# A change to a kernel

A Trainium2 kernel in raw Bass. Each change is traced through the code before it is run; then its result is given, and at the end why.

## The inputs

From the reference program:

~~~python
kernel_name = 'mk_flamingo_gated_d4_seqx_r4_5fc337'
~~~

The reference program's inputs, by name, type and shape:

~~~text
x: float32 [4, 512, 512]
ctx_512: float32 [4, 512, 128]
g_xattn: float32 [4]
g_ffn: float32 [4]
L0_xattn_W_k: float32 [128, 128]
L0_xattn_b_k: float32 [128]
L0_xattn_ln_gamma: float32 [512]
L0_xattn_ln_beta: float32 [512]
L0_ffn_W_syn: float32 [2048, 512]
L0_ffn_b_syn: float32 [2048]
L0_ffn_W_out: float32 [512, 2048]
L0_ffn_b_out: float32 [512]
L0_ffn_gamma: float32 [512]
L0_ffn_beta: float32 [512]
L1_xattn_Wq: float32 [128, 128]
L1_xattn_Wk: float32 [128, 128]
L1_xattn_gamma_raw: float32 []
L1_ffn_weight: float32 [512, 512]
L1_ffn_scale_weight: float32 [512]
L1_ffn_bias: float32 [512]
L2_xattn_Wq: float32 [2048, 512]
L2_xattn_w_kc_q: float32 [16, 128, 384]
L2_xattn_w_kc_kv: float32 [16, 128, 128]
L2_xattn_W_qr: float32 [16, 384, 64]
L2_xattn_W_kr: float32 [16, 128, 64]
L2_xattn_Wo: float32 [512, 2048]
L2_ffn_select_weight: float32 [8, 512, 8]
L2_ffn_select_mean_diff: float32 [8, 512]
L2_ffn_imp_center: float32 [8]
L2_ffn_imp_slope: float32 [8]
L2_ffn_lora_update: float32 [8, 512, 8]
L2_ffn_lora_degen: float32 [8, 512, 8]
L2_ffn_bias_w: float32 [8, 512]
L2_ffn_debias_w: float32 [8, 512]
L3_xattn_Wq: float32 [512, 512]
L3_xattn_Wkv_expand: float32 [1024, 128]
L3_xattn_Wout: float32 [512, 512]
L3_ffn_gate_w: float32 [2, 512]
L3_ffn_w_gate: float32 [2, 2048, 512]
L3_ffn_w_up: float32 [2, 2048, 512]
L3_ffn_w_down: float32 [2, 512, 2048]
~~~

## The kernel

This version passes the check below. Parts that the changes do not touch are left out, as marked.

~~~python
import math
from contextlib import ExitStack
import numpy as np
import concourse.bass as bass
from concourse import mybir
F32 = mybir.dt.float32
F32R = mybir.dt.float32r
I32 = mybir.dt.int32
ALU = mybir.AluOpType
ACT = mybir.ActivationFunctionType
AX = mybir.AxisListType
P = 128
B, S, D, DC = 4, 512, 512, 128
TILES = B * S // P
TB = S // P
C = D // P
HID = 2048
HC = HID // P
# ... lines 19 to 27 left out
class InOrder:
    def __init__(self, eng, sem):
        self.eng, self.sem, self.base, self.n = eng, sem, 0, 0
    def __call__(self, instruction):
        self.n += 1
        instruction.then_inc(self.sem, 1)
        self.eng.wait_ge(self.sem, self.base + self.n)
    def later(self, instruction):
        self.n += 1
        instruction.then_inc(self.sem, 1)
    def enter(self, i, per):
        outer = (self.base, self.n)
        self.base, self.n = self.base + self.n + i * per, 0
# ... lines 41 to 43 left out
        self.base, self.n = outer[0], outer[1] + turns * per
def program(nc, inp, out, stages=8):
    ctx = ExitStack()
    with ctx:
        sems = {}
        def sem(name):
            if name not in sems:
                sems[name] = ctx.enter_context(nc.semaphore(name))
            return sems[name]
        def sb(name, shape, dt=F32, where=ctx):
            return where.enter_context(nc.sbuf_tensor(name, shape, dt))
        ps = ctx.enter_context(nc.psum_tensor("ps", [P, 8, BANK], F32))
        X_rows = sb("X_rows", [P, TILES, ROW])
        X = X_rows[:, :, 0:D]
        tg = sb("tg", [P, 8])
# ... lines 59 to 68 left out
        def mm3(pe, o, l_hi, l_lo, r_hi, r_lo, start, stop):
            pe.matmul(o, l_hi, r_hi, start=start, stop=False)
            pe.matmul(o, l_hi, r_lo, start=False, stop=False)
            return pe.matmul(o, l_lo, r_hi, start=False, stop=stop)
        def plain(eng):
            eng.sem_inc(sem("plain"), 1)
        def end_stage(eng, n):
            eng.drain().then_inc(sem("stage_done"), 1)
            eng.wait_ge(sem("stage_done"), 4 * (n + 1))
# ... lines 78 to 149 left out
        stack = {}
        def mem(stage):
            stack[stage] = ExitStack()
            return lambda name, shape, dt=F32: sb(name, shape, dt, stack[stage])
        m = mem("A")
        b_raw_syn, b_raw_out = m("b_raw_syn", [P, C * HID]), m("b_raw_out", [P, C * HID])
        a_ctxT = m("a_ctxT", [P, B * S])
        a_ctx_hi, a_ctx_lo = m("a_ctx_hi", [P, B * S], F32R), m("a_ctx_lo", [P, B * S], F32R)
        a_wk = m("a_wk", [P, DC])
        a_wk_hi, a_wk_lo = m("a_wk_hi", [P, DC], F32R), m("a_wk_lo", [P, DC], F32R)
# ... lines 160 to 163 left out
        a_kv_hi, a_kv_lo = m("a_kv_hi", [P, 2, TB, DC], F32R), m("a_kv_lo", [P, 2, TB, DC], F32R)
# ... lines 165 to 167 left out
        b_tmp = m("b_tmp", [P, 2, HID], mybir.dt.bfloat16)
        b_abs_junk = m("b_abs_junk", [P, HID // 2])
        stack["A"].close()
# ... lines 171 to 179 stand in the diff
        b_st = m("b_st", [P, 16])
        b_tk = m("b_tk", [P, 6, TB])
        b_top, b_edge = m("b_top", [P, TB]), m("b_edge", [P, TB])
        b_ln = m("b_ln", [P, 3, 2, TB])
        stack["B"].close()
        b_weights = [w[:, :, :].rearrange("p a n -> p (a n)") for w in (b_tsyn, b_tout)]
        b_raw = [w[:, :] for w in (b_raw_syn, b_raw_out)]
        b_out = xn[:, 3, :]
        def b_y(n):
            return xn[:, 0 if n >= TILES - TB and n % 2 else 2, :]
# ... lines 190 to 195 stand in the diff
        c_x = m("c_x", [P, 4, TILES])
        c_junks = m("c_junks", [P, TILES, S], mybir.dt.bfloat16)
        c_junk = [c_junks[:, j, :] for j in range(TILES)]
# ... lines 199 to 215 stand in the diff
        d_w_hi, d_w_lo = m("d_w_hi", [P, C, D], F32R), m("d_w_lo", [P, C, D], F32R)
        d_rows = m("d_rows", [P, 2, D])
        stack["D"].close()
        m = mem("E")
        e_xs = m("e_xs", [P, 2, 2, 2, S], F32R)
        e_qkw = m("e_qkw", [P, 2, 2, E_QKW], F32R)
        e_g = m("e_g", [P, 2, 2, 2 * D], F32R)
        e_ctx = m("e_ctx", [P, TB, DC])
        e_cos, e_sin = m("e_cos", [P, TB, DC]), m("e_sin", [P, TB, DC])
        e_rot = m("e_rot", [P, TB, DC])
        e_kvr = m("e_kvr", [P, TB, DC])
        e_kvr_hi, e_kvr_lo = m("e_kvr_hi", [P, TB, DC], F32R), m("e_kvr_lo", [P, TB, DC], F32R)
# ... lines 228 to 301 left out
        def _(sp):
            sp.dma_start(X[:, 0:TB, :], inp["x"][:, 0:TB, :]).then_inc(sem("x_in"), 16)
            sp.dma_start(tg[:, 0:4], inp["g_xattn"].partition_broadcast(P)).then_inc(sem("tg_in"), 16)
            sp.dma_start(tg[:, 4:8], inp["g_ffn"].partition_broadcast(P)).then_inc(sem("tg_in"), 16)
            for dst, src in ((a_ctxT[:, :], inp["ctxT"]), (a_wk[:, :], inp["l0_wkT"])):
                sp.dma_start(dst, src).then_inc(sem("a_in"), 16)
            for dst, src in ((a_bk[:, :], inp["l0_bk"]), (a_gamma[:, :], inp["l0_gamma"].partition_broadcast(P)),
                             (a_beta[:, :], inp["l0_beta"].partition_broadcast(P))):
                sp.dma_start(dst, src).then_inc(sem("a_rows_in"), 16)
            for i in range(1, B):
                sp.wait_ge(sem("x_in"), 16 * i)
                sp.dma_start(X[:, i * TB:(i + 1) * TB, :], inp["x"][:, i * TB:(i + 1) * TB, :]).then_inc(sem("x_in"), 16)
            if stages > 1:
                for w, src in enumerate((inp["wsynT"], inp["woutT"])):
                    sp.dma_start(b_raw[w], src).then_inc(sem(f"b_in{w}"), 16)
                for dst, src in ((b_rows[:, 0, :], inp["ffn_gamma"]), (b_rows[:, 1, :], inp["ffn_beta"])):
                    sp.dma_start(dst, src.partition_broadcast(P)).then_inc(sem("b_rows_in"), 16)
                sp.wait_ge(sem("stage_done"), 4)
# ... lines 320 to 327 stand in the diff
                    sp.dma_start(w_blob[:, n % 2, :, :], inp["l2_heads"][n]).then_inc(sem(f"e_blob_in{n % 2}"), 16)
                    sp.dma_start(w_wkr[:, n % 2, :], inp["l2_wkr"][n]).then_inc(sem(f"e_blob_in{n % 2}"), 16)
                def c_pair_store(n):
                    sp.wait_ge(sem("e_mg"), 4 * (n + 1))
                    sp.wait_ge(sem("e_pair_made"), n + 1)
# ... lines 333 to 338 stand in the diff
                    c_pair_store(n)
                    if n + 2 < E_PAIRS:
                        c_blob_load(n + 2)
            if stages > 3:
                sp.wait_ge(sem("stage_done"), 12)
                for dst, src in ((d_w[:, :, :], inp["l1_wT"]), (d_rows[:, 0, :], inp["l1_scale"].partition_broadcast(P)),
                                 (d_rows[:, 1, :], inp["l1_bias"].partition_broadcast(P))):
                    sp.dma_start(dst, src).then_inc(sem("stage_in"), 16)
            if stages > 4:
                sp.wait_ge(sem("stage_done"), 16)
                sp.dma_start(e_ctx[:, :, :], inp["ctx"][0]).then_inc(sem("e_ctx_in"), 16)
                sp.dma_start(e_cos[:, :, :], inp["cos"]).then_inc(sem("e_tables"), 16)
                sp.dma_start(e_sin[:, :, :], inp["sin"]).then_inc(sem("e_tables"), 16)
# ... lines 352 to 362 left out
                for d in range(B * E_PAIRS):
# ... lines 364 to 382 left out
                    if d % E_PAIRS == 2 and d + E_PAIRS < B * E_PAIRS:
                        sp.wait_ge(sem("e_kvr"), d // E_PAIRS + 1)
                        sp.dma_start(e_ctx[:, :, :], inp["ctx"][d // E_PAIRS + 1]).then_inc(sem("e_ctx_in"), 16)
                e_g_load(B * E_PAIRS - 1)
            if stages > 5:
                sp.wait_ge(sem("stage_done"), 20)
                for dst, src in ((f_w[:, :, :], inp["l2_fw"]), (f_q[:, :, :], inp["l2_fq"]), (f_d[:, :], inp["l2_fd"]),
# ... lines 390 to 392 left out
                    sp.dma_start(dst, src).then_inc(sem("stage_in"), 16)
            if stages > 6:
                sp.wait_ge(sem("stage_done"), 24)
                for n, src in enumerate(("l3_wqT", "l3_woT", "l3_wkvT")):
                    sp.wait_ge(sem("g_raw_used"), n)
                    sp.dma_start(g_w if n < 2 else g_w[:, 0:2, :].rearrange("p a n -> p (a n)"), inp[src]).then_inc(sem("g_in"), 16)
                def g_ctx_load(i):
# ... lines 400 to 403 left out
                    sp.dma_start(g_ctxT[:, i % 2, :], inp["ctxT"][:, i * S:(i + 1) * S]).then_inc(sem("g_ctx_in"), 16)
                for i in range(B - 1):
                    g_ctx_load(i)
                for u, (kind, g, m_, bank) in enumerate(G_UNITS):
                    if u == G_INDEX["q", C - 1, 1]:
                        g_ctx_load(B - 1)
                    if kind == "k" or (kind == "q" and m_ == 1):
                        src, dst = {"q": ((g_q_hi, g_q_hi, g_q_lo), g_q3), "k": ((g_k_hi, g_k_lo, g_k_hi), g_k3)}[kind]
# ... lines 412 to 420 left out
            if stages > 7:
                sp.wait_ge(sem("stage_done"), 28)
                for e in range(2):
                    sp.dma_start(h_gw[:, e, :], inp["l3_gate"][e].partition_broadcast(P)).then_inc(sem("h_route_in"), 16)
                sp.dma_start(h_const[:, :], inp["route"]).then_inc(sem("h_route_in"), 16)
                def h_load(n, chunk):
# ... lines 427 to 429 left out
                    sp.dma_start(h_w[:, u, 0:2 * D], inp["l3_blob"][chunk, :, 0:2 * D]).then_inc(sem(f"h_gu_in{u}"), 16)
                    if n >= 2:
                        sp.wait_ge(sem("h_d_lo"), n - 1)
                    sp.dma_start(h_w[:, u, 2 * D:], inp["l3_blob"][chunk, :, 2 * D:]).then_inc(sem(f"h_d_in{u}"), 16)
# ... lines 434 to 439 left out
                first = [sp.value_load(h_go[0:1, s:s + 1], min_val=0, max_val=HC) for s in range(H_SLOTS)]
# ... lines 441 to 453 left out
        def _(pool):
# ... lines 455 to 472 left out
            if stages > 1:
                low, even, odd, cand, cnt, take = (b_tk[:, q, :] for q in range(6))
# ... lines 475 to 487 left out
                def b_round_pool(i, r):
                    now, then = (odd, even) if r % 2 else (even, odd)
                    for g in (2, 0, 3, 1):
                        q = slice(g, g + 1)
                        pool.wait_ge(sem(f"search_cnt{g}"), ROUNDS * i + r + 1)
                        if g == 1 and b_shared(i, r):
                            k(pool.tensor_scalar(take[:, q], cnt[:, q], float(HID - 2 * SYN_K), now[:, q], ALU.is_le, ALU.mult))
                        else:
                            enough = float(SYN_K if g < 2 else 2 * SYN_K - HID)
# ... lines 497 to 502 left out
                for i in range(B):
                    b_begin_pool(i)
                    for r in range(ROUNDS):
                        b_round_pool(i, r)
                        p = r // 2
                        if r % 2 == 0:
                            if p == 1 and i + 1 < B:
                                b_ln_pool(i + 1)
                            if i and p in (3, 5, 7, 9):
# ... lines 512 to 521 stand in the diff
                with pool.Fori(0, B) as i:
                    norm_pool(pool, "d", i)
                end_stage(pool, 3)
            if stages > 4:
                def e_rope_pool(i, part):
                    hd = DC // 2
                    if part == 0:
# ... lines 529 to 533 left out
                        k(pool.tensor_tensor(e_rot[:, :, 0:hd], e_ctx[:, :, hd:DC], e_sin[:, :, 0:hd], ALU.mult))
                    if part == 1:
                        k(pool.tensor_tensor(e_rot[:, :, hd:DC], e_ctx[:, :, 0:hd], e_sin[:, :, hd:DC], ALU.mult))
# ... lines 537 to 612 left out
        def _(act):
            act.wait_ge(sem("tg_in"), 32)
            act.activation(tg[:, :], tg[:, :], ACT.Tanh).then_inc(sem("tg"), 1)
            act.wait_ge(sem("a_in"), 32)
            act.activation(a_ctx_hi[:, :], a_ctxT[:, :], ACT.Copy).then_inc(sem("weights_hi"), 1)
            act.activation(a_wk_hi[:, :], a_wk[:, :], ACT.Copy).then_inc(sem("weights_hi"), 1)
# ... lines 619 to 676 left out
            if stages > 1:
                cand, cnt = b_tk[:, 3, :], b_tk[:, 4, :]
                def b_xn_scalar(i, t):
                    act.wait_ge(sem("b_ln"), i + 1)
                    act.activation(xn[:, t % 2, :], X[:, i * TB + t, :], ACT.Identity, bias=b_ln[:, i % 3, 1, t:t + 1],
                                   scale=b_ln[:, i % 3, 0, t:t + 1]).then_inc(sem("ln_xn"), 1)
# ... lines 683 to 686 left out
                def b_hidden_scalar(i, j, q):
                    n = (i * TB + j) * 4 + q
                    act.wait_ge(sem("b_hT_ps"), n + 1)
                    if n >= 2:
                        act.wait_ge(sem("b_hT_used"), n - 1)
                    act.activation(xT_hi[:, :, (2 + q % 2) * P:(3 + q % 2) * P], ps[:, q % 2, :].rearrange("p (c t) -> p c t", c=4), ACT.Copy)\
                        .then_inc(sem("b_hT_hi"), 1)
                def b_rest_scalar(i, j):
# ... lines 695 to 697 left out
                    act.activation(b_y(n), X[:, n, :], ACT.Identity, bias=b_ln[:, i % 3, 1, j:j + 1], scale=b_ln[:, i % 3, 0, j:j + 1])\
                        .then_inc(sem("b_rest"), 1)
                def b_count_scalar(i, r, g):
# ... lines 701 to 706 stand in the diff
                    b_turned_scalar(0, t)
                    if t + 2 < TB:
                        b_xn_scalar(0, t + 2)
                for i in range(B):
                    for p in range(ROUNDS // 2):
# ... lines 712 to 718 left out
                        if i + 1 < B:
                            for t in range(TB):
                                if p == B_XN[t]:
# ... lines 722 to 727 stand in the diff
                            b_count_scalar(i, 2 * p + 1, 1)
                for j in range(TB):
                    for q in range(4):
# ... lines 731 to 759 stand in the diff
                    for j in range(g * TB, (g + 1) * TB):
                        act.activation(c_junk[j], c_sim[:, j, :], ACT.Sign, bias=cand[:, j:j + 1], accum_out=cnt[:, j:j + 1])\
                            .then_inc(sem(f"search_cnt{g}"), 1)
# ... lines 763 to 765 left out
                def c_wkr_scalar(d):
# ... lines 767 to 769 left out
                    act.activation(w_qkw[:, d % 2, 0, C * P:E_QKW], w_wkr[:, d % 2, :], ACT.Copy).then_inc(sem("e_wkr_hi"), 1)
                def c_qkw_scalar(n):
                    d, u = divmod(n, 2)
# ... lines 773 to 775 left out
                    act.activation(w_qkw[:, d % 2, 0, 0:C * P].rearrange("p (c n) -> p c n", c=C)[:, :, u * E_R:(u + 1) * E_R],
# ... lines 777 to 793 left out
            if stages > 3:
# ... lines 795 to 801 left out
                act.activation(d_w_hi[:, :, :], d_w[:, :, :], ACT.Copy).then_inc(sem("weights_hi"), 1)
# ... lines 803 to 865 left out
            if stages > 5:
# ... lines 867 to 877 left out
                act.wait_ge(sem("stage_in"), 192)
                act.activation(f_w_hi[:, :, :], f_w[:, :, :], ACT.Copy).then_inc(sem("weights_hi"), 1)
                act.activation(f_d_hi[:, :], f_d[:, :], ACT.Copy).then_inc(sem("weights_hi"), 1)
                f_squares_scalar(0)
                for i in range(B):
                    act.wait_ge(sem("f_z"), i + 1)
                    act.activation(f_g[:, 1, :, :], f_g[:, 0, :, :], ACT.Exp, scale=-1.0).then_inc(sem("f_e"), 1)
# ... lines 885 to 891 left out
            if stages > 6:
                for n, dst in enumerate((g_wq_hi, g_wo_hi)):
                    act.wait_ge(sem("g_in"), 16 * (n + 1))
                    act.activation(dst[:, :, :], g_w, ACT.Copy).then_inc(sem("weights_hi"), 1)
                act.wait_ge(sem("g_in"), 48)
                act.activation(g_wkv_hi[:, :], g_w[:, 0:2, :].rearrange("p a n -> p (a n)"), ACT.Copy).then_inc(sem("weights_hi"), 1)
                act.wait_ge(sem("g_mask"), 1)
                act.activation(g_mask_b[:, :], g_mask[:, :], ACT.Copy).then_inc(sem("weights_hi"), 1)
                act.activation(g_ident_b[:, :], ident[:, :], ACT.Copy).then_inc(sem("weights_hi"), 1)
# ... lines 901 to 903 left out
                def g_unit_scalar(u):
# ... lines 905 to 911 left out
                    if kind == "q":
                        if g and not m_:
                            act.wait_ge(sem("g_q3"), G_STACKED * g)
                        act.activation(g_q_hi[:, G_HALF[m_]], ps[:, bank, 0:S // 2], ACT.Copy, scale=G_SCALE).then_inc(sem("g_unit_hi"), 1)
# ... lines 916 to 953 left out
            if stages > 7:
# ... lines 955 to 977 left out
                act.activation(h_r[:, 5, :], h_r[:, 4, :], ACT.Exp).then_inc(sem("h_e"), 1)
# ... lines 979 to 994 left out
        def _(dve):
# ... lines 996 to 998 left out
            def var_vector():
                dve.wait_ge(k.sem, k.base + k.n)
                for j in range(TB):
                    k.later(dve.bn_aggr(ln_mv[:, j, :], ln_stats[:, j, :]))
                dve.wait_ge(k.sem, k.base + k.n)
# ... lines 1004 to 1012 left out
            dve.wait_ge(sem("weights_hi"), HI_BEFORE["a"] + 2)
# ... lines 1014 to 1020 left out
            dve.sem_inc(sem("weights"), 1)
# ... lines 1022 to 1044 left out
            def a_norm_vector(n):
# ... lines 1046 to 1049 left out
                dve.tensor_reduce(st[:, 9:10], sim, AX.X, ALU.max, negate=True).then_inc(sem("a_max"), 1)
# ... lines 1051 to 1061 left out
            dve.wait_ge(sem("tg"), 1)
            dve.wait_ge(sem("a_rows_in"), 48)
            a_stats_vector(0)
            for n in range(TILES):
# ... lines 1066 to 1086 left out
                if n == 3:
                    dve.wait_ge(sem("b_in0"), 16)
                    dve.tensor_reduce(b_abs[:, 0:1], b_raw[0], AX.X, ALU.add, apply_absolute_value=True).then_inc(sem("b_abs0"), 1)
# ... lines 1090 to 1104 left out
            if stages > 1:
                low, even, odd, cand, cnt, take = (b_tk[:, q, :] for q in range(6))
# ... lines 1107 to 1119 left out
                def b_z_vector(i, t, quarters):
                    for q in quarters:
                        dve.wait_ge(sem("b_z_ps"), (i * TB + t) * 4 + q + 1)
                        dve.scalar_tensor_tensor(b_z[:, i % 2, t, q * BANK:(q + 1) * BANK], ps[:, 4 + q, :], b_st[:, 2:3],
                                                 b_bsyn[:, q * BANK:(q + 1) * BANK], ALU.mult, ALU.add).then_inc(sem("b_z_used"), 1)
                def b_top_vector(i, t):
                    dve.wait_ge(sem("b_z_used"), (i * TB + t + 1) * 4)
                    k.later(dve.tensor_reduce(b_top[:, t:t + 1], b_z[:, i % 2, t, :], AX.X, ALU.max))
                def b_begin_vector(i):
                    dve.wait_ge(k.sem, k.base + k.n)
# ... lines 1130 to 1153 left out
                def b_sum_vector(i, j):
                    n = i * TB + j
                    dve.wait_ge(sem("b_hT_used"), (n + 1) * 4)
# ... lines 1157 to 1160 left out
                    k(dve.bn_stats(b_st[:, 9:15], b_y(n)))
                    k(dve.bn_aggr(b_st[:, 4:6], b_st[:, 9:15]))
                    dve.tensor_scalar(b_st[:, 7:8], b_st[:, 5:6], LN_EPS, None, ALU.add).then_inc(sem("row_var"), 1)
                def b_tail_vector(i, j):
                    n = i * TB + j
                    k(dve.scalar_tensor_tensor(b_y(n), b_y(n), b_st[:, 4:5], b_rows[:, 0, :], ALU.subtract, ALU.mult))
# ... lines 1167 to 1172 stand in the diff
                dve.sem_inc(sem("weights"), 1)
                b_means_vector(0)
                dve.wait_ge(sem("b_bsyn_in"), 32)
# ... lines 1176 to 1183 left out
                for i in range(B):
                    for p in range(ROUNDS // 2):
# ... lines 1186 to 1200 left out
                        if i + 1 < B:
# ... lines 1202 to 1208 left out
                            for t in range(TB):
                                for v in range(2):
                                    if p == B_LOW[t] + 1 + v:
# ... lines 1212 to 1217 stand in the diff
                    b_mask_vector(i, 0)
# ... lines 1219 to 1251 stand in the diff
                            .then_inc(sem("c_A"), 1)
                def c_add_vector(i):
                    for n in range(i * TB, (i + 1) * TB):
                        dve.wait_ge(sem("c_AT_ps"), n + 1)
# ... lines 1256 to 1267 stand in the diff
                dve.wait_ge(k.sem, k.base + k.n)
# ... lines 1269 to 1282 stand in the diff
                k.later(dve.tensor_scalar(times, rstd, 1.0, None, ALU.add))
                k(dve.scalar_tensor_tensor(plus, c_mv[:, :, 0], -1.0, rstd, ALU.mult, ALU.mult))
                def c_count_vector(h, t):
# ... lines 1286 to 1288 left out
                    dve.tensor_scalar(c_junk[j], c_sim[:, j, :], cand[:, j:j + 1], 0.0, ALU.is_ge, ALU.add, accum_out=cnt[:, j:j + 1])\
                        .then_inc(sem(f"search_cnt{h % 2}"), 1)
                def c_fold_vector(n):
                    k.later(dve.tensor_scalar(X[:, n, :], X[:, n, :], times[:, n:n + 1], plus[:, n:n + 1], ALU.mult, ALU.add))
                def c_qkw_vector(n):
                    d, u = divmod(n, 2)
                    made = [w_qkw[:, d % 2, q, 0:C * P].rearrange("p (c n) -> p c n", c=C)[:, :, u * E_R:(u + 1) * E_R] for q in range(2)]
# ... lines 1296 to 1298 left out
                def c_g_vector(n):
                    d, u = divmod(n, 2)
# ... lines 1301 to 1321 left out
                dve.wait_ge(sem("c_e"), TILES)
# ... lines 1323 to 1329 left out
            if stages > 3:
# ... lines 1331 to 1342 left out
                dve.wait_ge(sem("stage_in"), 96)
# ... lines 1344 to 1348 left out
                dve.wait_ge(sem("weights_hi"), HI_BEFORE["d"] + 1)
                dve.tensor_tensor(d_w_lo[:, :, :], d_w[:, :, :], d_w_hi[:, :, :].bitcast(F32), ALU.subtract).then_inc(sem("weights"), 1)
                for n in range(TILES):
# ... lines 1352 to 1361 left out
                    dve.wait_ge(k.sem, k.base + k.n)
# ... lines 1363 to 1366 left out
            if stages > 4:
                def e_unit_vector(u):
                    kind, d, m_, bank = E_UNITS[u]
                    if kind == "y":
# ... lines 1371 to 1374 left out
                        dve.scalar_tensor_tensor(X[:, n, :], ps[:, bank, :], tg[:, 2:3], X[:, n, :], ALU.mult, ALU.add).then_inc(sem("e_unit"), 1)
# ... lines 1376 to 1401 left out
                def e_recip_vector(h):
                    dve.wait_ge(sem("exp"), TB * (h + 1))
                    dve.reciprocal(e_st[:, h % 2, 8:12], e_st[:, h % 2, 4:8]).then_inc(sem("e_recip"), 1)
# ... lines 1405 to 1452 left out
            if stages > 5:
# ... lines 1454 to 1467 left out
                def f_gate_vector(i):
# ... lines 1469 to 1475 left out
                    dve.wait_ge(k.sem, k.base + k.n)
# ... lines 1477 to 1509 left out
                dve.wait_ge(sem("weights_hi"), HI_BEFORE["f"] + 2)
# ... lines 1511 to 1513 left out
                dve.sem_inc(sem("weights"), 1)
                dve.wait_ge(sem("f_const_ps"), 1)
                k(dve.tensor_copy(f_const[:, :], ps[:, 5, 0:F_N]))
                for i in range(B):
# ... lines 1518 to 1522 left out
                    for j in range(TB):
# ... lines 1524 to 1528 left out
                        dve.wait_ge(k.sem, k.base + k.n)
# ... lines 1530 to 1533 left out
            if stages > 6:
                for n, (dst, hi) in enumerate(((g_wq_lo, g_wq_hi), (g_wo_lo, g_wo_hi))):
                    dve.wait_ge(sem("weights_hi"), HI_BEFORE["g"] + n + 1)
                    dve.tensor_tensor(dst[:, :, :], g_w, hi[:, :, :].bitcast(F32), ALU.subtract).then_inc(sem("g_raw_used"), 1)
                dve.wait_ge(sem("weights_hi"), HI_BEFORE["g"] + 5)
                dve.tensor_tensor(g_wkv_lo[:, :], g_w[:, 0:2, :].rearrange("p a n -> p (a n)"), g_wkv_hi[:, :].bitcast(F32), ALU.subtract)\
                    .then_inc(sem("weights"), 1)
# ... lines 1541 to 1543 left out
                def g_unit_vector(u):
# ... lines 1545 to 1562 left out
                    if kind == "v":
                        hi, lo = (v[:, :, :, 0:G_HD] for v in (g_v_hi, g_v_lo))
# ... lines 1565 to 1617 left out
            if stages > 7:
# ... lines 1619 to 1632 left out
                dve.wait_ge(k.sem, k.base + k.n)
# ... lines 1634 to 1638 left out
                for q, by in enumerate((1, 2, 4, 8)):
                    src, dst = h_cum[:, q % 2, :], h_cum[:, 1 - q % 2, :]
# ... lines 1641 to 1653 left out
                dve.wait_ge(k.sem, k.base + k.n)
# ... lines 1655 to 1664 left out
                dve.wait_ge(k.sem, k.base + k.n)
# ... lines 1666 to 1700 left out
                def h_turned_vector(s, j, bank):
                    hi, lo = (x[:, :, j * P:(j + 1) * P] for x in h_xT[s % 2])
                    dve.wait_ge(sem("ln_xT_hi"), TB * xT_turn("h", 0) + h_used(s) + j + 1)
                    dve.tensor_tensor(lo, ps[:, bank, :].rearrange("p (c t) -> p c t", c=C), hi.bitcast(F32), ALU.subtract).then_inc(sem("ln_xT"), 1)
# ... lines 1705 to 1750 left out
        def _(pe):
            pe.wait_ge(sem("consts"), 1)
            def a_keys_tensor(i):
# ... lines 1754 to 1757 left out
                mm3(pe, ps[:, 2, :], a_wk_hi[:, :], a_wk_lo[:, :], a_ctx_hi[:, q], a_ctx_lo[:, q], True, True).then_inc(sem("a_ps"), 1)
# ... lines 1759 to 1811 left out
            if stages > 1:
                pe.wait_ge(sem("b_ternary"), 2 * B_PIECES)
                pe.wait_ge(sem("weights"), READY["b"])
# ... lines 1815 to 1821 left out
                def b_z_tensor(i, t, quarters):
                    x = slice(t % 2 * P, (t % 2 + 1) * P)
                    pe.wait_ge(sem("ln_xT"), TB * xT_turn("b", i) + t + 1)
                    for q in quarters:
                        n = (i * TB + t) * 4 + q
                        if n >= 4:
                            pe.wait_ge(sem("b_z_used"), n - 3)
# ... lines 1829 to 1833 left out
                def b_hidden_tensor(i, j, q):
# ... lines 1835 to 1840 left out
                    u.then_inc(sem("b_hT_ps"), 1)
                def b_out_tensor(i, j, q):
# ... lines 1843 to 1846 left out
                        pe.wait_ge(sem("b_y_used"), n - (i == B - 1 and j > 0))
                    for c in range(4):
                        for part in (xT_hi, xT_lo):
# ... lines 1850 to 1855 stand in the diff
                        b_turn_tensor(0, t + 1)
                    b_z_tensor(0, t, range(4))
                for i in range(B):
# ... lines 1859 to 1861 left out
                    for p in range(ROUNDS // 2):
# ... lines 1863 to 1868 left out
                        if i + 1 < B:
                            for t in range(TB):
                                if p == B_XN[t]:
                                    b_turn_tensor(i + 1, t)
# ... lines 1873 to 1905 stand in the diff
                        pe.wait_ge(sem(f"e_blob_in{d % 2}"), 32 * (d // 2 + 1))
                    raw = w_blob[:, d % 2, u, :]
                    kcq, wqr, wq, wkv, wo = (raw[:, a:b] for a, b in zip(E_CUTS, E_CUTS[1:]))
# ... lines 1909 to 1932 left out
            if stages > 3:
# ... lines 1934 to 1942 left out
                pe.wait_ge(sem("weights"), READY["d"])
# ... lines 1944 to 2044 left out
            if stages > 5:
# ... lines 2046 to 2061 left out
                def f_y_tensor(i, j):
# ... lines 2063 to 2067 left out
                    mm3(pe, ps[:, 6 + j % 2, :], f_mT_hi[:, q], f_mT_lo[:, q], f_d_hi[:, :], f_d_lo[:, :], True, True).then_inc(sem("y_ps"), 1)
                for j in range(TB):
                    f_turn_tensor(0, j)
                pe.wait_ge(sem("weights"), READY["f"])
# ... lines 2072 to 2091 left out
            if stages > 6:
                pe.wait_ge(sem("weights"), READY["g"])
# ... lines 2094 to 2174 left out
            if stages > 7:
# ... lines 2176 to 2184 left out
                def h_gate_up(n):
# ... lines 2186 to 2193 left out
                    hi, lo = h_xT[s % 2]
# ... lines 2195 to 2223 left out
                end_stage(pe, 7)
NEG = -1.0e30
HI_BEFORE = {"a": 0, "c": 2, "d": 4, "f": 5, "g": 7, "h": 12}
READY = {stage: n + 1 for n, stage in enumerate("abcdfgh")}
E_HEADS, E_R, E_CQ = 16, 64, 384
E_CUTS = np.cumsum([0, E_CQ, 3 * E_R, D, DC, D]).tolist()
# ... lines 2230 to 2235 stand in the diff
    units = [("c", 0, 0)] + [("t", 0, j) for j in range(TB)] + [(kind, d, m) for d in range(2) for kind, m in (("k", 0), ("q", 0), ("q", 1))]
    first, slots = len(units), []
    for n in range(E_ALL):
        (i, step), d = divmod(n, E_HEADS), n // 2
# ... lines 2240 to 2265 left out
    last, after = {}, {}
# ... lines 2267 to 2274 left out
G_HD = 32
# ... lines 2276 to 2285 left out
def g_schedule():
    units = [("k", 0, 0)] + [("t", 0, j) for j in range(TB)] + [("q", 0, 0), ("q", 0, 1), ("k", 1, 0), ("q", 1, 0), ("q", 1, 1)]
    first, slots = len(units), []
# ... lines 2289 to 2303 left out
    last, after = {}, {}
# ... lines 2305 to 2314 left out
H_SLOTS, H_TURN = B + 1, 7
# ... lines 2316 to 2325 left out
SIM1_SCALE = 1.0 / (math.sqrt(32.0) * 4)
# ... lines 2327 to 2393 left out
~~~

## The check

Each version is built for the chip and then run in the instruction-level simulator with its race detector on. The run must end, and the outputs must be finite and agree with the reference within bounds. A version can fail by a data race, a semaphore race, a deadlock, NaN or inf, wrong values, a read of memory that it has not written, or a refusal by the build. The simulator fills memory that was never written with NaN and refuses most reads of bytes that still belong to an earlier tile. The race detector takes semaphore waits and drains, with what follows from them, as order. Queue order serves between TensorE's matmuls and transposes, except in the row-tile case below; on another engine it does not order a compute instruction's write after an earlier compute instruction's read, whatever the distance. It also counts as data races, when nothing orders them, two engines on one PSUM bank and 32-partition quadrant, reads included; two matmuls from different row tiles of one tiling mode into one bank and quadrant; and two Pool instructions in which different Q7 cores both read or both write the same 16 partitions, the cores being counted from each operand's start partition. A wait on an engine's compute instruction covers its earlier compute instructions. Most reads of SBUF or PSUM bytes last written under another tensor's name are refused, padding included.

## Change 1, to the kernel above

~~~diff
--- before.py
+++ after.py
@@ -171,9 +171,9 @@
         m = mem("B")
         b_tsyn = m("b_tsyn", [P, C, HID], F32R)
         b_tout = m("b_tout", [P, HC, D], F32R)
+        b_bsyn = m("b_bsyn", [P, HID])
         b_z = m("b_z", [P, 2, TB, HID])
         b_junk = m("b_junk", [P, TB, HID], mybir.dt.int8)
-        b_bsyn = m("b_bsyn", [P, HID])
         b_rows = m("b_rows", [P, 2, D])
         b_abs = m("b_abs", [P, 1 + 2 * B_PIECES])
         b_edges = m("b_edges", [P, 2, 2])
@@ -190,6 +190,14 @@
         m = mem("C")
         c_sim = m("c_sim", [P, TILES, S])
         c_a = m("c_a", [P, TILES, S])
+        m1 = mem("C1")
+        c_ctx_hi, c_ctx_lo = m1("c_ctx_hi", [P, B * S], F32R), m1("c_ctx_lo", [P, B * S], F32R)
+        c_w = m1("c_w", [P, 2, DC])
+        c_w_hi, c_w_lo = m1("c_w_hi", [P, 2, DC], F32R), m1("c_w_lo", [P, 2, DC], F32R)
+        c_qk_hi, c_qk_lo = m1("c_qk_hi", [P, 2, 2, S], F32R), m1("c_qk_lo", [P, 2, 2, S], F32R)
+        stack["C1"].close()
+        w_blob = m("w_blob", [P, 2, 2, E_RAW])
+        w_qkw = m("w_qkw", [P, 2, 2, E_QKW], F32R)
         c_tk = m("c_tk", [P, 6, TILES])
         c_g = m("c_g", [P, 4])
         c_stats, c_mv = m("c_stats", [P, TILES, 6]), m("c_mv", [P, TILES, 2])
@@ -199,17 +207,7 @@
         w_g = m("w_g", [P, 2, 2, 2 * D], F32R)
         w_u = m("w_u", [P, 2, E_R])
         w_wkr = m("w_wkr", [P, 2, P])
-        m = mem("C1")
-        c_ctxT = m("c_ctxT", [P, B * S])
-        c_ctx_hi, c_ctx_lo = m("c_ctx_hi", [P, B * S], F32R), m("c_ctx_lo", [P, B * S], F32R)
-        c_w = m("c_w", [P, 2, DC])
-        c_w_hi, c_w_lo = m("c_w_hi", [P, 2, DC], F32R), m("c_w_lo", [P, 2, DC], F32R)
-        c_qk_hi, c_qk_lo = m("c_qk_hi", [P, 2, 2, S], F32R), m("c_qk_lo", [P, 2, 2, S], F32R)
-        stack["C1"].close()
-        m = mem("C1")
-        w_blob = m("w_blob", [P, 2, 2, E_RAW])
-        w_qkw = m("w_qkw", [P, 2, 2, E_QKW], F32R)
-        stack["C1"].close()
+        c_ctxT = c_sim[:, TILES - TB:TILES, :].rearrange("p t s -> p (t s)")
         stack["C"].close()
         m = mem("D")
         d_w = m("d_w", [P, C, D])
@@ -320,8 +318,9 @@
                 sp.dma_start(b_bsyn[:, :], inp["b_syn"].partition_broadcast(P)).then_inc(sem("b_bsyn_in"), 16)
                 sp.dma_start(b_out, inp["b_out"].partition_broadcast(P)).then_inc(sem("b_bsyn_in"), 16)
             if stages > 2:
-                sp.wait_ge(sem("stage_done"), 8)
-                for dst, src in ((c_ctxT[:, :], inp["ctxT"]), (c_w[:, :, :], inp["l1_wqkT"]),
+                sp.wait_ge(sem("b_z_used"), TILES * 4)
+                sp.wait_ge(sem("b_hT_ps"), (TILES - TB) * 4)
+                for dst, src in ((c_ctxT, inp["ctxT"]), (c_w[:, :, :], inp["l1_wqkT"]),
                                  (c_g[:, 0:1], inp["l1_gamma_raw"].partition_broadcast(P))):
                     sp.dma_start(dst, src).then_inc(sem("stage_in"), 16)
                 def c_blob_load(n):
@@ -333,6 +332,7 @@
                     sp.dma_start(e_qkw_kept[n], w_qkw[:, n % 2, :, :].bitcast(F32)).then_inc(sem(f"e_pair_kept{n % 2}"), 16)
                     sp.dma_start(e_g_kept[n], w_g[:, n % 2, :, :].bitcast(F32)).then_inc(sem(f"e_pair_kept{n % 2}"), 16)
                 sp.wait_ge(sem("c_sim_ps"), TILES)
+                sp.wait_ge(sem("b_hT_ps"), TILES * 4)
                 c_blob_load(0)
                 c_blob_load(1)
                 for n in range(E_PAIRS):
@@ -512,10 +512,10 @@
                                 b_row_pool((i - 1) * TB + (p - 3) // 2)
                 for j in range(TB):
                     b_row_pool((B - 1) * TB + j)
-                end_stage(pool, 1)
             if stages > 2:
                 pool.wait_ge(sem("row_var"), 2 * TILES + 1)
                 pool.tensor_tensor(c_x[:, 1, :], c_x[:, 0, :], minus_half[:, 0:1].broadcast_to([P, TILES]), ALU.pow).then_inc(sem("row_rstd"), 1)
+                end_stage(pool, 1)
                 search_pool(pool, k, B, ROUNDS * B, *(c_tk[:, r, :] for r in range(6)), TB, SIM_K, S)
                 end_stage(pool, 2)
             if stages > 3:
@@ -701,6 +701,20 @@
                     act.wait_ge(sem(f"search_try{g}"), search_tries(i, r))
                     act.activation(b_junk[:, g, :], b_z[:, i % 2, g, :], ACT.Sign, bias=cand[:, g:g + 1], scale=-1.0 if g == 1 else 1.0,
                                    accum_out=cnt[:, g:g + 1]).then_inc(sem(f"search_cnt{g}"), 1)
+                def c_split_scalar():
+                    act.wait_ge(sem("stage_in"), 48)
+                    act.activation(c_ctx_hi[:, :], c_ctxT, ACT.Copy).then_inc(sem("weights_hi"), 1)
+                    act.activation(c_w_hi[:, :, :], c_w[:, :, :], ACT.Copy).then_inc(sem("weights_hi"), 1)
+                    act.activation(c_g[:, 1:2], c_g[:, 0:1], ACT.Exp, scale=-1.0).then_inc(sem("c_g"), 1)
+                def c_qk_scalar(i):
+                    if i >= 2:
+                        act.wait_ge(sem("c_sim_ps"), TB * (i - 1))
+                    for w in range(2):
+                        act.wait_ge(sem("c_qk_ps"), i * 2 + w + 1)
+                        act.activation(c_qk_hi[:, i % 2, w, :], ps[:, C_QK[w], :], ACT.Copy).then_inc(sem("c_qk_hi"), 1)
+                def c_sim_scalar(n):
+                    act.wait_ge(sem("c_sim_ps"), n + 1)
+                    act.activation(c_sim[:, n, :], ps[:, C_SIM[n % 2], :], ACT.Copy, scale=SIM1_SCALE).then_inc(sem("c_sim"), 1)
                 b_xn_scalar(0, 0)
                 b_xn_scalar(0, 1)
                 for t in range(TB):
@@ -722,6 +736,10 @@
                                     b_xn_scalar(i + 1, t)
                                 if p == B_LOW[t]:
                                     b_turned_scalar(i + 1, t)
+                        if i == B - 1 and p == C_SPLIT:
+                            c_split_scalar()
+                        if i == B - 1 and p == C_SPLIT + 2:
+                            c_qk_scalar(0)
                         b_count_scalar(i, 2 * p + 1, 2)
                         b_count_scalar(i, 2 * p + 1, 3)
                         if b_shared(i, 2 * p + 1):
@@ -731,29 +749,14 @@
                         b_hidden_scalar(B - 1, j, q)
                         if q == 1:
                             b_rest_scalar(B - 1, j)
-                end_stage(act, 1)
+                        if q == 2 and j + 1 < TB:
+                            c_qk_scalar(j + 1)
+                        c_sim_scalar(j * TB + q)
             if stages > 2:
-                act.wait_ge(sem("stage_in"), 48)
-                act.activation(c_ctx_hi[:, :], c_ctxT[:, :], ACT.Copy).then_inc(sem("weights_hi"), 1)
-                act.activation(c_w_hi[:, :, :], c_w[:, :, :], ACT.Copy).then_inc(sem("weights_hi"), 1)
-                act.activation(c_g[:, 1:2], c_g[:, 0:1], ACT.Exp, scale=-1.0).then_inc(sem("c_g"), 1)
-                def c_qk_scalar(i):
-                    if i >= 2:
-                        act.wait_ge(sem("c_sim_ps"), TB * (i - 1))
-                    for w in range(2):
-                        act.wait_ge(sem("c_qk_ps"), i * 2 + w + 1)
-                        act.activation(c_qk_hi[:, i % 2, w, :], ps[:, 2 * (i % 2) + w, :], ACT.Copy).then_inc(sem("c_qk_hi"), 1)
-                c_qk_scalar(0)
-                for i in range(B):
-                    if i + 1 < B:
-                        c_qk_scalar(i + 1)
-                    for j in range(TB):
-                        n = i * TB + j
-                        act.wait_ge(sem("c_sim_ps"), n + 1)
-                        act.activation(c_sim[:, n, :], ps[:, 4 + j, :], ACT.Copy, scale=SIM1_SCALE).then_inc(sem("c_sim"), 1)
-                act.wait_ge(sem("c_sim"), TILES)
+                act.wait_ge(sem("b_hT_used"), TILES * 4)
                 for n in range(TILES):
                     act.activation(c_a[:, n, :], c_sim[:, n, :], ACT.Sigmoid).then_inc(sem("c_e"), 1)
+                end_stage(act, 1)
                 cand, cnt = c_tk[:, 3, :], c_tk[:, 4, :]
                 def c_count_scalar(r, g):
                     act.wait_ge(sem(f"search_try{g}"), search_tries(B, r))
@@ -1167,6 +1170,26 @@
                     dve.wait_ge(sem("row_rstd"), TILES + n + 1)
                     k(dve.scalar_tensor_tensor(b_y(n), b_y(n), b_st[:, 8:9], b_rows[:, 1, :], ALU.mult, ALU.add))
                     dve.tensor_tensor(X[:, n, :], X[:, n, :], b_y(n), ALU.add).then_inc(sem("b_tail"), 1)
+                def c_split_vector():
+                    dve.wait_ge(sem("stage_in"), 48)
+                    dve.wait_ge(sem("weights_hi"), HI_BEFORE["c"] + 2)
+                    k(dve.tensor_tensor(c_ctx_lo[:, :], c_ctxT, c_ctx_hi[:, :].bitcast(F32), ALU.subtract))
+                    dve.tensor_tensor(c_w_lo[:, :, :], c_w[:, :, :], c_w_hi[:, :, :].bitcast(F32), ALU.subtract).then_inc(sem("weights"), 1)
+                    dve.wait_ge(sem("c_g"), 1)
+                    k(dve.tensor_scalar(c_g[:, 1:2], c_g[:, 1:2], 1.0, None, ALU.add))
+                    k(dve.reciprocal(c_g[:, 1:2], c_g[:, 1:2]))
+                    k(dve.tensor_scalar(c_g[:, 2:3], c_g[:, 1:2], -1.0, 1.0, ALU.mult, ALU.add))
+                    k(dve.tensor_tensor(c_g[:, 2:3], c_g[:, 2:3], tg[:, 1:2], ALU.mult))
+                    k(dve.tensor_scalar(c_g[:, 3:4], c_g[:, 1:2], 0.5, None, ALU.mult))
+                    k(dve.tensor_tensor(c_g[:, 3:4], c_g[:, 3:4], tg[:, 1:2], ALU.mult))
+                def c_qk_vector(i):
+                    for w in range(2):
+                        dve.wait_ge(sem("c_qk_hi"), i * 2 + w + 1)
+                        dve.tensor_tensor(c_qk_lo[:, i % 2, w, :], ps[:, C_QK[w], :], c_qk_hi[:, i % 2, w, :].bitcast(F32), ALU.subtract)\
+                            .then_inc(sem("c_qk"), 1)
+                def c_max_vector(n):
+                    dve.wait_ge(sem("c_sim"), n + 1)
+                    k.later(dve.tensor_reduce(c_tk[:, 1, n:n + 1], c_sim[:, n, :], AX.X, ALU.max, apply_absolute_value=True))
                 b_stats_vector(0)
                 dve.wait_ge(sem("b_rows_in"), 32)
                 k(dve.tensor_scalar(b_rows[:, :, :], b_rows[:, :, :], tg[:, 4:5], None, ALU.mult))
@@ -1212,6 +1235,10 @@
                                         b_z_vector(i + 1, t, range(2 * v, 2 * v + 2))
                                 if p == B_TOP[t]:
                                     b_top_vector(i + 1, t)
+                        if i == B - 1 and p == C_SPLIT:
+                            c_split_vector()
+                        if i == B - 1 and p == C_SPLIT + 2:
+                            c_qk_vector(0)
                     b_end_vector(i)
                     if i + 1 < B:
                         b_begin_vector(i + 1)
@@ -1219,33 +1246,21 @@
                 for j in range(TB):
                     for q in range(4):
                         b_hidden_vector(B - 1, j, q)
+                        if j + q:
+                            c_max_vector(j * TB + q - 1)
                         if q == 1 and j:
                             b_sum_vector(B - 1, j - 1)
                         if q == 2 and j + 1 < TB:
                             b_mask_vector(B - 1, j + 1)
+                        if q == 2 and j + 1 < TB:
+                            c_qk_vector(j + 1)
                     if j:
                         b_tail_vector(B - 1, j - 1)
+                c_max_vector(TILES - 1)
                 b_sum_vector(B - 1, TB - 1)
                 b_tail_vector(B - 1, TB - 1)
                 dve.wait_ge(sem("b_tail"), TILES)
-                end_stage(dve, 1)
             if stages > 2:
-                dve.wait_ge(sem("stage_in"), 48)
-                dve.wait_ge(sem("weights_hi"), HI_BEFORE["c"] + 2)
-                k(dve.tensor_tensor(c_ctx_lo[:, :], c_ctxT[:, :], c_ctx_hi[:, :].bitcast(F32), ALU.subtract))
-                dve.tensor_tensor(c_w_lo[:, :, :], c_w[:, :, :], c_w_hi[:, :, :].bitcast(F32), ALU.subtract).then_inc(sem("weights"), 1)
-                dve.wait_ge(sem("c_g"), 1)
-                k(dve.tensor_scalar(c_g[:, 1:2], c_g[:, 1:2], 1.0, None, ALU.add))
-                k(dve.reciprocal(c_g[:, 1:2], c_g[:, 1:2]))
-                k(dve.tensor_scalar(c_g[:, 2:3], c_g[:, 1:2], -1.0, 1.0, ALU.mult, ALU.add))
-                k(dve.tensor_tensor(c_g[:, 2:3], c_g[:, 2:3], tg[:, 1:2], ALU.mult))
-                k(dve.tensor_scalar(c_g[:, 3:4], c_g[:, 1:2], 0.5, None, ALU.mult))
-                k(dve.tensor_tensor(c_g[:, 3:4], c_g[:, 3:4], tg[:, 1:2], ALU.mult))
-                def c_qk_vector(i):
-                    for w in range(2):
-                        dve.wait_ge(sem("c_qk_hi"), i * 2 + w + 1)
-                        dve.tensor_tensor(c_qk_lo[:, i % 2, w, :], ps[:, 2 * (i % 2) + w, :], c_qk_hi[:, i % 2, w, :].bitcast(F32), ALU.subtract)\
-                            .then_inc(sem("c_qk"), 1)
                 def c_mask_vector(i):
                     for n in range(i * TB, (i + 1) * TB):
                         dve.scalar_tensor_tensor(c_a[:, n, :], c_sim[:, n, :], low[:, n:n + 1], c_a[:, n, :], ALU.is_ge, ALU.mult)\
@@ -1256,12 +1271,8 @@
                         dve.scalar_tensor_tensor(X[:, n, :], ps[:, n % 8, :], c_g[:, 3:4], X[:, n, :], ALU.mult, ALU.add).then_inc(sem("c_AT_used"), 1)
                 var, rstd, times, plus = (c_x[:, r, :] for r in range(4))
                 low, even, odd, cand, cnt, take = (c_tk[:, r, :] for r in range(6))
-                c_qk_vector(0)
-                for i in range(B):
-                    for n in range(i * TB, (i + 1) * TB):
-                        k.later(dve.bn_stats(c_stats[:, n, :], X[:, n, :]))
-                    if i + 1 < B:
-                        c_qk_vector(i + 1)
+                for n in range(TILES):
+                    k.later(dve.bn_stats(c_stats[:, n, :], X[:, n, :]))
                 dve.wait_ge(k.sem, k.base + k.n)
                 for n in range(TILES):
                     k.later(dve.bn_aggr(c_mv[:, n, :], c_stats[:, n, :]))
@@ -1269,14 +1280,11 @@
                 dve.tensor_scalar(var, c_mv[:, :, 1], LN_EPS, None, ALU.add).then_inc(sem("row_var"), 1)
                 for first, sign in ((TILES // 2, -1.0), (0, 1.0)):
                     q = slice(first, first + TILES // 2)
-                    for n in range(first, first + TILES // 2):
-                        dve.wait_ge(sem("c_sim"), n + 1)
-                        k.later(dve.tensor_reduce(even[:, n:n + 1], c_sim[:, n, :], AX.X, ALU.max, apply_absolute_value=True))
-                    dve.wait_ge(k.sem, k.base + k.n)
                     k(dve.tensor_scalar(low[:, q], even[:, q], -sign, None, ALU.mult))
                     if sign < 0:
                         k(dve.tensor_scalar(even[:, q], even[:, q], sign, None, ALU.mult))
                     search_start(dve, k, low, even, odd, cand, q)
+                end_stage(dve, 1)
                 dve.wait_ge(sem("row_rstd"), 2 * TILES + 1)
                 plain(dve)
                 k(dve.tensor_scalar(rstd, rstd, c_g[:, 2:3], None, ALU.mult))
@@ -1850,6 +1858,22 @@
                             u = pe.matmul(ps[:, b_bank(n), :], part[:, c, x], b_tout[:, 4 * q + c, :], start=(q == 0 and c == 0 and part is xT_hi),
                                           stop=(q == 3 and c == 3 and part is xT_lo))
                     u.then_inc(sem("b_hT_used"), 1)
+                def c_qk_tensor(i):
+                    if i:
+                        pe.wait_ge(sem("c_qk"), 2 * i)
+                    for w in range(2):
+                        q = slice(i * S, (i + 1) * S)
+                        mm3(pe, ps[:, C_QK[w], :], c_w_hi[:, w, :], c_w_lo[:, w, :], c_ctx_hi[:, q], c_ctx_lo[:, q], True, True)\
+                            .then_inc(sem("c_qk_ps"), 1)
+                def c_sim_tensor(n):
+                    i, j = divmod(n, TB)
+                    if j == 0:
+                        pe.wait_ge(sem("c_qk"), 2 * (i + 1))
+                    if n >= 2:
+                        pe.wait_ge(sem("c_sim"), n - 1)
+                    hi, lo = c_qk_hi[:, i % 2, :, :], c_qk_lo[:, i % 2, :, :]
+                    q = slice(j * P, (j + 1) * P)
+                    mm3(pe, ps[:, C_SIM[n % 2], :], hi[:, 0, q], lo[:, 0, q], hi[:, 1, :], lo[:, 1, :], True, True).then_inc(sem("c_sim_ps"), 1)
                 b_turn_tensor(0, 0)
                 for t in range(TB):
                     if t + 1 < TB:
@@ -1873,33 +1897,19 @@
                                 for v in range(2):
                                     if p == B_LOW[t] + v:
                                         b_z_tensor(i + 1, t, range(2 * v, 2 * v + 2))
+                pe.wait_ge(sem("weights"), READY["c"])
+                c_qk_tensor(0)
                 for q in range(2):
                     b_hidden_tensor(B - 1, 0, q)
                 for n in range(4 * TB):
                     b_out_tensor(B - 1, n // 4, n % 4)
                     if n + 2 < 4 * TB:
                         b_hidden_tensor(B - 1, (n + 2) // 4, (n + 2) % 4)
+                    c_sim_tensor(n)
+                    if n % 4 == 1 and n // 4 + 1 < TB:
+                        c_qk_tensor(n // 4 + 1)
                 end_stage(pe, 1)
             if stages > 2:
-                pe.wait_ge(sem("weights"), READY["c"])
-                def c_qk_tensor(i):
-                    if i >= 2:
-                        pe.wait_ge(sem("c_qk"), 2 * (i - 1))
-                    for w in range(2):
-                        q = slice(i * S, (i + 1) * S)
-                        mm3(pe, ps[:, 2 * (i % 2) + w, :], c_w_hi[:, w, :], c_w_lo[:, w, :], c_ctx_hi[:, q], c_ctx_lo[:, q], True, True)\
-                            .then_inc(sem("c_qk_ps"), 1)
-                c_qk_tensor(0)
-                for i in range(B):
-                    if i + 1 < B:
-                        c_qk_tensor(i + 1)
-                    pe.wait_ge(sem("c_qk"), 2 * (i + 1))
-                    hi, lo = c_qk_hi[:, i % 2, :, :], c_qk_lo[:, i % 2, :, :]
-                    for j in range(TB):
-                        if i:
-                            pe.wait_ge(sem("c_sim"), (i - 1) * TB + j + 1)
-                        q = slice(j * P, (j + 1) * P)
-                        mm3(pe, ps[:, 4 + j, :], hi[:, 0, q], lo[:, 0, q], hi[:, 1, :], lo[:, 1, :], True, True).then_inc(sem("c_sim_ps"), 1)
                 for n in range(E_HEADS):
                     d, u = divmod(n, 2)
                     if u == 0:
@@ -2230,6 +2240,7 @@
 E_RAW = E_CUTS[-1]
 E_QKW = C * P + P
 W_FIRST = 2
+C_QK, C_SIM, C_SPLIT = (3, 5), (6, 7), 10
 E_ALL, E_PAIRS, E_STACKED = B * E_HEADS, E_HEADS // 2, 4 * 16
 E_KEYS = 6 * 16
 def e_schedule():
~~~

### Trace

1. Hunks in order.
 - B pool: `b_bsyn` moves in front of `b_z`.
 - C pool: `C1` is nested after `c_a`; `w_blob`, `w_qkw` follow on its bytes; `c_ctxT` becomes a view of `c_sim[:, 12:16]`.
 - SP: the stage C loads wait on `b_z_used` 64 and `b_hT_ps` 48 instead of `stage_done` 8; blob loads also wait on `b_hT_ps` 64.
 - Pool: `end_stage(pool, 1)` moves below the `pow`.
 - ACT: split, qk and sim copies move into stage B; the sigmoid loop is preceded by `b_hT_used` 64 in place of `c_sim` 16; `end_stage(act, 1)` moves after it.
 - DVE: split, qk and the maxima move into B; `end_stage(dve, 1)` moves after `search_start`.
 - PE: `c_qk_tensor`, `c_sim_tensor` are interleaved with `b_out_tensor`.
 - Constants: `C_QK` banks 3, 5; `C_SIM` banks 6, 7; `C_SPLIT` 10.

2. Layout, in KiB from the pool base. B: `b_tsyn` 0-32, `b_tout` 32-64, `b_bsyn` 64-72, `b_z` 72-136 (half 0 is 72-104, half 1 is 104-136), `b_junk` 136-144, `b_rows` from 144. Its start is unchanged, so the early DMA to `b_rows` is unaffected. C: `c_sim` 0-32, `c_a` 32-64; C1 is 8+8+1+1+1+8+8 = 35, so 64-99. `w_blob` is 4*1728*4 = 27, so 64-91; `w_qkw` is 91-101. `c_tk` to `c_x` end near 102.2, `c_junks` near 118.2, `w_wkr` near 135.7. Apart from `c_a`, on `b_tout`, and `w_wkr`, in half 1, everything that stage B now writes early lies in `b_tsyn`, `b_bsyn` or half 0.

3. Do the early DMAs overwrite live bytes? `c_ctxT` is at 24-32, in `b_tsyn`. `b_z_used` 64 means every z product was consumed, so `b_tsyn` and `b_bsyn` are finished with. Half 0 last belongs to i = 2; `sp.wait_ge(sem("b_hT_ps"), (TILES - TB) * 4)` is 48, the last transpose of i = 2, which follows its masks. This closes for 64-104.

4. Do the copies of `c_sim` destroy `c_ctxT` too soon? Tiles 12 to 15 are on it. ACT's reads raise `weights_hi` to 4, DVE waits for that, reads `c_ctxT`, and raises `weights` to 3; PE waits `READY["c"]` = 3 before `c_qk_tensor(0)`. ACT writes tile 12 only after `c_sim_ps` 13. The chain closes both reads. HI_BEFORE["c"] = 2 agrees with two increments from stage A and none from B.

5. PSUM. B uses banks 0, 1 for hidden and 4-7 for z; z reads were finished before the DMA of step 3. `b_bank` and the turn banks are left out, so their distance from 3 and 5 cannot be formed. `c_sim_tensor(n)` waits for `c_sim` n-1: at n=2 for 1, at n=7 for 6, at n=15 for 14, exactly the copy that frees its bank. `c_qk_tensor(i)` waits `c_qk` 2*i, which follows ACT's and DVE's reads of both banks. DVE reads bank 3 only after ACT's increment for it. The sim and qk pairs close.

6. `c_qk_hi` slots: at i=2 ACT waits `c_sim_ps` 4, at i=3 it waits 8, so the sims of i-2 are complete; DVE's `c_qk_lo` write follows through `c_qk_hi`. Closed.

7. Deadlock? PE in the last i first needs `weights` 3, from p = 10 on DVE and ACT; the DMA there needs hidden rows of i = 2, which Pool's rows at p = 3, 5, 7, 9 suggest lie earlier. At p = 12 ACT and DVE need `c_qk_ps`, issued before PE needs the last masks. ROUNDS is left out. In the tail at j: ACT sim(4j+1) needs PE's out(4j+1) and hidden(4j+3), mask j already made. PE then issues qk(j+1), which ACT copies before sim(4j+2). PE's hidden(4j+4) needs mask j+1, and DVE reaches it after max(4j+1), whose copy ACT made at q=1. At q=3, DVE's max(4j+2) needs a copy ACT makes at q=2. No cycle appears; the first row and j=3 only drop terms.

8. Stage ends. Pool's `pow` waits `row_var` 33 = 16+16+1, raised by DVE before its `end_stage`; DVE waits `row_rstd` only after the barrier. All four engines still make one stage-1 increment, so 8 is met. `even` is `c_tk[:, 1]`, the row that `c_max_vector` fills; the wait on `k.sem` after `bn_stats` covers those `k.later` writes. X is read after `b_tail` 16.

9. Blob loads: `c_sim_ps` 16 ends the reads of C1, and `b_hT_ps` 64 ends half 1, on which `w_wkr` lies. `c_a` covers `b_tout`; ACT's `b_hT_used` 64 comes from the last out product. Closed for those overwrites.

10. The removed wait: what orders `act.activation(c_a[:, n, :], c_sim[:, n, :], ACT.Sigmoid)` after the `c_sim` copies? Both are on ACT. The old line `act.wait_ge(sem("c_sim"), TILES)` waited for all 16 copies. The new `act.wait_ge(sem("b_hT_used"), TILES * 4)` follows PE's `b_out_tensor(B - 1, 3, 3)`, which is issued before `c_sim_tensor(15)`. Up to then PE has waited for `c_sim` 13 in `c_sim_tensor(14)`, so tiles 0-12 are covered.

11. Can other waits cover 13 to 15? `c_sim_tensor(15)` waits `c_sim` 14, and ACT's `c_sim_scalar(15)` waits `c_sim_ps` 16, which covers tile 13 as well. `c_sim` 15 is awaited only by DVE's `c_max_vector(14)`, and 16 by `c_max_vector(15)`; neither has a path back to ACT before the sigmoids. `end_stage(act, 1)` with its drain stands after the loop. So the writes of tiles 14 and 15 reach sigmoid 14 and 15 by ACT queue order alone.

12. Does queue order suffice? The check counts waits and drains as order and gives queue order only to TensorE. The Trainium skill's VectorE page says that a same-engine read after write is not made safe by the pipeline flush, and reports the same stale read for a ScalarE accumulator output used by the next operation. It also says that one intervening DVE operation removed the effect there; here 15 ACT instructions separate each pair. On silicon stale data is therefore unlikely, and simulated values should stay right. For the detector no semaphore path exists, and the distance supplies none. The finding stands as an unordered write and read of `c_sim[:, 14:16, :]`.

13. Weighing: layout, early loads, slots, waits and barriers close, apart from the left-out banks and ROUNDS. The one access without an ordering line is the sigmoid of tiles 14 and 15, on every schedule. The forecast is a data race on ACT, with the reservation that the detector might accept a distant same-engine read after write.

Verdict before the run: it fails with a data race (chance of passing: 37 in 100).

### Result

The version failed with a data race.

~~~text
RaceCondition: Single-core race (core 0)
READ(c_sim) without proper synchronization with prior op WRITE(c_sim) which is Activation instruction #465, but this READ is only synchronized with Activation instructions through #464.
Prior Instruction I-7205 : ACT Activation wait:S[c_sim_ps]>=16 out=[dt.float32@c_sim_set+7680:[[8192, 128], [1, 512]]] in=[dt.float32@ps_set+3584:[[4096, 128], [1, 512]], 0, 0.044194173824159216, 0] func=ActivationFunctionType.Copy  update:S[c_sim]++1
Current Instruction I-7222 : ACT Activation out=[dt.float32@c_a_set+7680:[[8192, 128], [1, 512]]] in=[dt.float32@c_sim_set+7680:[[8192, 128], [1, 512]], 0, 1, 0] func=ActivationFunctionType.Sigmoid  update:S[c_e]++1
~~~

## Trying a fix

Steps 10 and 11 found this fault. Offset 7680 is tile 15: its copy is Activation #465, I-7205, and its sigmoid is I-7222, ordered only through #464. Tile 14, also named there, precedes #464. The repair must restore the `c_sim` 16 wait beside `b_hT_used` 64.

~~~diff
--- before.py
+++ after.py
@@ -755,4 +755,5 @@
             if stages > 2:
                 act.wait_ge(sem("b_hT_used"), TILES * 4)
+                act.wait_ge(sem("c_sim"), TILES)
                 for n in range(TILES):
                     act.activation(c_a[:, n, :], c_sim[:, n, :], ACT.Sigmoid).then_inc(sem("c_e"), 1)
~~~

The sixteenth `c_sim` increment belongs to the copy of tile 15, so the wait orders every copy before the sigmoids. All sixteen increments come from earlier ACT instructions, so no deadlock or new count arises. `b_hT_used` stays, since `c_a` lies on `b_tout`. The remaining risk is a race in stage C that this stop hid, such as a left-out bank or an overlay; the printed barriers and blob waits cover those seen. Chance of passing: 86 in 100.

The patched version passed the check.

The run confirms that the restored wait closes the reported race and that no later race was hidden behind it; the patched version was not run on a chip. The patch cures the fault. "The repair must restore" is too strong: a drain on ACT, or the wait moved to just before the tile 15 sigmoid, would also order the pair.

## Why change 1 failed

The rule comes from the check: off TensorE, only waits and drains order a read after a write. Before the change, the removed wait for all copies on `c_sim` supplied that order.

On a chip (not run) harm is unlikely: 15 sigmoids of 512 elements separate the pair, and the ScalarE page gives back-to-back ACTIVATEs an overlap of about 93 ns. The Trainium skill's VectorE page reports a stale ScalarE accumulator read only with no intervening operation.

The trace in hindsight. The forecast was right. Step 10 decided it, by asking what replaced the removed wait.

Step 11 is false in "the writes of tiles 14 and 15 reach sigmoid 14 and 15 by ACT queue order alone": only tile 15 does, since copy 14 precedes the last hidden copy, which `b_hT_used` 64 covers. The wait in `b_out_tensor` that carries this is left out of the print; the message's "through #464", the instruction just before copy 15, bears it out. Step 12 repeats this as `c_sim[:, 14:16, :]`, and its "15 ACT instructions separate each pair" holds for tile 15; tile 14 has 16. Step 13's "sigmoid of tiles 14 and 15" is likewise tile 15 alone.

The result settles the reservation about a distant same-engine read. Steps 5 and 7 left `b_bank` and ROUNDS open; the patched version leaves both unchanged and passes, so neither fails the check.

To carry over. When a same-engine wait is replaced by one on another engine's progress, find the last instruction of the producing engine that the new wait covers, counting neighbours in its queue, and compare it with the last write that is read.
